# A change to a kernel

A Trainium2 kernel in raw Bass. Each change is traced through the code before it is run; then its result is given, and at the end why.

## The inputs

From the reference program:

~~~python
kernel_name = 'mk_macaron_d2_jaxref_r8_e247c4'
~~~

The reference program's inputs, by name, type and shape:

~~~text
L0_attn_x: float32 [4, 1024, 128]
L0_attn_router_w: float32 [128, 4]
L0_attn_in_w: float32 [4, 128, 772]
L0_attn_conv_w: float32 [4, 512, 4]
L0_attn_conv_b: float32 [4, 512]
L0_attn_dt_bias: float32 [4, 4]
L0_attn_A_log: float32 [4, 4]
L0_attn_D_skip: float32 [4, 4]
L0_attn_norm_w: float32 [4, 256]
L0_attn_out_w: float32 [4, 256, 128]
L0_ffn_w1s: float32 [128, 512]
L0_ffn_w2s: float32 [128, 512]
L0_ffn_w3s: float32 [512, 128]
L0_ffn_W1: float32 [8, 128, 512]
L0_ffn_W2: float32 [8, 128, 512]
L0_ffn_W3: float32 [8, 512, 128]
L0_ffn_Wg: float32 [128, 8]
L1_attn_w_q: float32 [16, 128]
L1_attn_b_q: float32 [16]
L1_attn_w_k: float32 [16, 128]
L1_attn_b_k: float32 [16]
L1_ffn_W1: float32 [8, 128, 512]
L1_ffn_b1: float32 [8, 512]
L1_ffn_W2: float32 [8, 512, 128]
L1_ffn_b2: float32 [8, 128]
L1_ffn_Wg: float32 [128, 8]
L1_ffn_bg: float32 [8]
~~~

## The kernel

This version passes the check below. Parts that the changes do not touch are left out, as marked.

~~~python
import numpy as np
import concourse.bass as bass
from concourse import mybir
from contextlib import ExitStack
F32 = mybir.dt.float32
BF16 = mybir.dt.bfloat16
I32 = mybir.dt.int32
U32 = mybir.dt.uint32
ALU = mybir.AluOpType
ACT = mybir.ActivationFunctionType
AX = mybir.AxisListType
ds = bass.ds
STAGES = ("ffn0", "mamba", "ffn0", "ffn1", "attn", "ffn1")
P = 128
D = 128
BATCH, SEQ = 4, 1024
TOK = BATCH * SEQ
NT = TOK // P
# ... lines 19 to 24 left out
ME, MH = 4, 4
ZW, CW = 256, 512
HD = ZW // MH
MEH = ME * MH
# ... lines 29 to 31 left out
LEAD = 4
class Signal:
    def __init__(self, nc, ctx, name, unit=1, lead=LEAD):
        self.sem = ctx.enter_context(nc.semaphore(name))
        self.unit = unit
        self.base = self.lead = lead * unit
    def at(self, n):
        return n * self.unit + self.base
    def close(self, total):
        self.base += total * self.unit
class Bench:
# ... lines 43 to 51 left out
    def counter(self, name, unit=1, lead=LEAD):
        if name not in self.counters:
            self.counters[name] = Signal(self.nc, self.ctx, name, unit, lead)
            self.new.append(self.counters[name])
        return self.counters[name]
    def settle(self, eng):
        eng.sem_inc(self.counters["settled"].sem, 1)
    def start(self):
        if self.new:
            with self.nc.Block() as block:
                @block.sync
                def _(sp):
                    for s in self.new:
                        if s.lead:
                            sp.sem_inc(s.sem, s.lead)
# ... lines 67 to 87 left out
def rounds(eng, n, lag, ring, step, fetch=None):
    def fixed(t):
        return lambda behind: (t - behind, (t - behind) % ring, (t - behind) // ring) if 0 <= t - behind < n else None
    full = (n - lag) // ring
    for t in range(lag):
        step(fixed(t), lambda behind: fetch(t, 1, behind)[0])
    with eng.Fori(0, full) as i:
        held = {}
        def ahead(q):
            def expert(behind):
                if behind not in held:
                    held[behind] = fetch(i * ring + lag, ring, behind)
                return held[behind][q]
            return expert
        for q in range(ring):
            step(lambda behind: (i * ring + (lag + q - behind), (lag + q - behind) % ring,
                                 i + (lag + q - behind) // ring), ahead(q))
    for t in range(lag + full * ring, n + lag):
        step(fixed(t), lambda behind: fetch(t, 1, behind)[0])
def weave(eng, groups, units, ahead, behind, step):
    def fixed(t):
        return lambda d: divmod(t + d, units) if 0 <= t + d < groups * units else None
    for t in range(-ahead, behind):
        step(fixed(t))
    with eng.Fori(0, groups - 1) as g:
        for u in range(behind, units + behind):
            step(lambda d: (g + (u + d) // units, (u + d) % units))
    for t in range((groups - 1) * units + behind, groups * units + behind):
        step(fixed(t))
def prepare(k, router, nr, loads, keep_rows):
    with ExitStack() as stack:
        back = k.scope(stack)("back", [P, NG, k.pending, GRP, D]) if k.pending else None
        normalised(k, back, router, nr, loads, keep_rows)
def normalised(k, back, router, nr, loads, keep_rows):
    nc = k.nc
    top, x, xn = k.pending, k.x, k.xn
    k.pending = 0
    weights_in = k.counter("weights_in", 16)
    var_ready, rstd_ready, xn_ready = (k.counter(n) for n in ("prep_var_ready", "prep_rstd_ready", "prep_xn_ready"))
    own, pool_own = k.counter("prep_vector_step"), k.counter("prep_pool_step")
    transposed, xt_copied, routed, logits_kept = (
        k.counter(n) for n in ("prep_transposed", "prep_xt_copied", "prep_routed", "prep_logits_kept"))
    stored = k.counter("prep_stored", 16)
# ... lines 131 to 135 left out
    with nc.Block() as block:
        @block.vector
        def _(dve):
            V = nc.vector
            def statistics(g):
                r = g % 2
                take_back(k, dve, g, top, back, returned)
                for j in range(GRP):
                    ins = V.bn_stats(stat[:, r, j, :], x[:, (g * GRP + j) * D:(g * GRP + j + 1) * D])
# ... lines 145 to 149 left out
            def normalise(g):
                r = g % 2
                dve.wait_ge(rstd_ready.sem, rstd_ready.at(g + 1))
                for j in range(GRP):
                    t = g * GRP + j
                    ins = V.tensor_scalar(xn[:, t, :], x[:, t * D:(t + 1) * D],
# ... lines 156 to 173 left out
        def _(sp):
# ... lines 175 to 177 left out
            if keep_rows:
                for g in range(NG):
                    sp.wait_ge(xn_ready.sem, xn_ready.at(g + 1))
                    sp.dma_start(rows[:, g * GRP:(g + 1) * GRP, :], xn[:, g * GRP:(g + 1) * GRP, :]).then_inc(stored.sem, 16)
                sp.wait_ge(stored.sem, stored.at(NG))
# ... lines 183 to 225 left out
    if keep_rows:
        stored.close(NG)
    close_back(k, top, returned)
def back_counters(k):
    k.first_added, k.added = k.counter("back_first_added"), k.counter("back_added")
    return [k.counter(f"back_returned{g}", 16) for g in range(NG)]
def bring_back(k, sp, top, back, returned):
    if not top:
        return
    kept = k.y_rows[0:TOK * top, :].rearrange("(p c t) d -> p c t d", p=P, c=top)
    for g in range(NG):
        for c in range(top):
            sp.dma_start(back[:, g, c], kept[:, c, g * GRP:(g + 1) * GRP, :]).then_inc(returned[g].sem, 16)
def take_back(k, dve, g, top, back, returned):
    if not top:
        return
    V = k.nc.vector
    dve.wait_ge(returned[g].sem, returned[g].at(top))
    if top == 1:
        xg = k.x[:, g * GRP * D:(g + 1) * GRP * D]
# ... lines 246 to 249 left out
    for c in range(top):
        for j in range(GRP):
            t = g * GRP + j
            xt = k.x[:, t * D:(t + 1) * D]
# ... lines 254 to 266 left out
def route(k, top, slots, alone):
    nc = k.nc
    own = k.counter("route_vector_step")
    marks, counted = k.counter("route_marks_ready"), k.counter("route_counted")
    weights, expd = k.counter("route_difference_ready"), k.counter("route_exp_done")
# ... lines 272 to 278 left out
    V = nc.vector
    k.start()
    with nc.Block() as block:
        @block.vector
        def _(dve):
            do = Chain(dve, own)
            logit, eq, sel = L3, r3[4], [r3[0], r3[1]]
            for c in range(top):
                do(V.tensor_reduce(k.best[:, c, :], logit, AX.X, ALU.max))
                do(V.tensor_tensor(eq, logit, bcast(k.best[:, c, :], 2, NE), ALU.is_equal))
                do(V.tensor_tensor(eq, eq, bcast(k.falling[:, :], 1, NT), ALU.mult))
                do(V.tensor_reduce(k.small[:, 0:NT], eq, AX.X, ALU.max))
                do(V.tensor_tensor(sel[c], eq, bcast(k.small[:, 0:NT], 2, NE), ALU.is_equal))
# ... lines 292 to 326 left out
            do(V.tensor_scalar(k.erow[:, 0:slots], k.iota[:, 0:slots], k.e8[:, 1, 1:2], None, ALU.is_ge))
            for e in range(2, NE):
                do(V.scalar_tensor_tensor(k.erow[:, 0:slots], k.iota[:, 0:slots], k.e8[:, 1, e:e + 1],
                                          k.erow[:, 0:slots], ALU.is_ge, ALU.add))
            for shift in range(4):
                do(V.tensor_copy(k.slot_expert[:, shift, shift:shift + slots], k.erow[:, 0:slots]))
            if alone:
                with dve.Fori(0, NB // 2) as i:
                    for r in range(2):
                        place_vector(k, dve, i * 2 + r, r, slots, top)
                place_end(k, dve, NB, slots, top)
            k.route_steps = do.n
        @block.scalar
        def _(act):
            if top == 2:
                act.wait_ge(weights.sem, weights.at(1))
                nc.scalar.activation(k.small[:, 0:NT], k.small[:, 0:NT], ACT.Exp).then_inc(expd.sem, 1)
        @block.tensor
        def _(pe):
            pe.wait_ge(marks.sem, marks.at(1))
            nc.tensor.matmul(ps_rank, k.before[:, :], k.marks[:, :], start=True, stop=True)
            nc.tensor.matmul(ps_cnt, k.ones_bf[:, :], k.marks[:, :], start=True, stop=True).then_inc(counted.sem, 1)
            if alone:
                open_table(k, slots)
                with pe.Fori(0, NB // 2) as i:
                    for r in range(2):
                        place_tensor(k, pe, i * 2 + r, r, slots)
    own.close(k.route_steps)
    marks.close(1)
    counted.close(1)
    if top == 2:
        weights.close(1)
        expd.close(1)
    if alone:
        close_places(k, NB, top)
def place_counters(k):
    k.onehot, k.placed, k.place_own = (k.counter(f"place_{n}") for n in ("onehot_ready", "done", "step"))
def close_places(k, batches, top):
    k.onehot.close(batches)
    k.placed.close(batches)
    k.place_own.close(5 if top == 1 else 8)
def place_vector(k, dve, n, r, slots, top):
    V = k.nc.vector
    dve.wait_ge(k.placed.sem, k.placed.at(n - 1))
    for j in range(GRP):
        t = n * GRP + j
        V.tensor_scalar(k.oh_lane[:, r, j, :], k.iota_bf[:, 0:P], k.lo[:, ds(t, 1)], None, ALU.is_equal)
        V.tensor_scalar(k.oh_slot[:, r, j, 0:slots], k.iota_bf[:, 0:slots], k.hi[:, ds(t, 1)],
                        k.lane[:, top - 1:top], ALU.is_equal, ALU.mult)
        ins = V.tensor_scalar(k.oh_slot[:, r, j, slots:2 * slots], k.iota_bf[:, 0:slots], k.hi[:, ds(t, 1)],
                              k.tile_of[:, ds(t, 1)], ALU.is_equal, ALU.mult)
    ins.then_inc(k.onehot.sem, 1)
def place_end(k, dve, batches, slots, top):
    V, table, own = k.nc.vector, k.ps[:, 6, 0:2 * slots], k.place_own
    do = Chain(dve, own)
# ... lines 382 to 388 stand in the diff
        do(V.tensor_scalar(i, second, float(2 * NT - 1), None, ALU.add))
        do(V.tensor_single_scalar(i, i, NT - 1, ALU.bitwise_and))
        do(V.tensor_copy(tf, i))
        do(V.scalar_tensor_tensor(k.slot_token[:, 0:slots], f, 0.5, tf, ALU.mult, ALU.add))
    do(V.scalar_tensor_tensor(f, second, -1.0, f, ALU.add, ALU.add))
    if top == 1:
        do(V.tensor_scalar(k.slot_token[:, 0:slots], f, 0.0, None, ALU.max))
    do(V.tensor_tensor(k.slot_row[:, 0:slots], f, z, ALU.add))
def open_table(k, slots):
    k.nc.tensor.matmul(k.ps[:, 6, 0:2 * slots], k.ones_bf[:, :], k.zeros_bf[:, 0:2 * slots], start=True,
                       stop=False, skip_group_check=True)
def place_tensor(k, pe, n, r, slots):
    pe.wait_ge(k.onehot.sem, k.onehot.at(n + 1))
    for j in range(GRP):
        ins = k.nc.tensor.matmul(k.ps[:, 6, 0:2 * slots], k.oh_lane[:, r, j, :], k.oh_slot[:, r, j, 0:2 * slots],
                                 start=False, stop=False, skip_group_check=True)
    ins.then_inc(k.placed.sem, 1)
def shared(k, slots):
    nc = k.nc
    place_counters(k)
    up, acted, ready, down_done, added = (k.counter(f"shared_{n}") for n in ("up", "acted", "inner_ready", "down", "added"))
    w12, w3 = k.w12[:, NE, :], k.w3[:, NE]
    h1, h2, py = k.ps[:, 0:2, :], k.ps[:, 2:4, :], k.ps[:, 4:6, :]
    NU = NG * FB
    k.start()
    with nc.Block() as block:
        @block.tensor
        def _(pe):
            def up_block(g, b):
                u, r = g * FB + b, b % 2
                pe.wait_ge(ready.sem, ready.at(u - 1))
                nc.tensor.matmul(h1[:, r, :], w12[:, b * P:(b + 1) * P], k.xnT[:, ds(g * GRP * P, GRP * P)],
                                 start=True, stop=True)
                nc.tensor.matmul(h2[:, r, :], w12[:, FF + b * P:FF + (b + 1) * P],
                                 k.xnT[:, ds(g * GRP * P, GRP * P)], start=True, stop=True).then_inc(up.sem, 1)
            def down_group(g, r):
                pe.wait_ge(ready.sem, ready.at((g + 1) * FB))
                pe.wait_ge(added.sem, added.at(g - 1))
                for j in range(GRP):
                    for b in range(FB):
                        ins = nc.tensor.matmul(py[:, r, j * P:(j + 1) * P], k.inner[:, r, b, j * P:(j + 1) * P],
                                               w3[:, b, :], start=(b == 0), stop=(b == FB - 1))
                ins.then_inc(down_done.sem, 1)
            def up_group(g, r, i):
                for b in range(FB):
                    up_block(g, b)
            def down(g, r, i):
                place_tensor(k, pe, g, r, slots)
                down_group(g, r)
            open_table(k, slots)
            in_turn(pe, NG, up_group, down)
        @block.scalar
        def _(act):
            with act.Fori(0, NG) as g:
                for b in range(FB):
                    u = g * FB + b
                    act.wait_ge(up.sem, up.at(u + 1))
                    act.wait_ge(ready.sem, ready.at(u - 1))
                    nc.scalar.activation(k.gl[:, b % 2, :], h1[:, b % 2, :], ACT.Gelu).then_inc(acted.sem, 1)
        @block.vector
        def _(dve):
            def inner(g, r):
                dve.wait_ge(down_done.sem, down_done.at(g - 1))
                for b in range(FB):
                    u = g * FB + b
                    dve.wait_ge(acted.sem, acted.at(u + 1))
                    nc.vector.tensor_tensor(k.inner[:, r, b, :], k.gl[:, b % 2, :], h2[:, b % 2, :],
                                            ALU.mult).then_inc(ready.sem, 1)
            def add(g, r):
                dve.wait_ge(down_done.sem, down_done.at(g + 1))
                xg = k.x[:, ds(g * GRP * D, GRP * D)]
                nc.vector.scalar_tensor_tensor(xg, py[:, r, :], 0.5, xg, ALU.mult, ALU.add).then_inc(added.sem, 1)
            def ahead(g, r, i):
                inner(g, r)
                place_vector(k, dve, g, r, slots, 1)
            in_turn(dve, NG, ahead, lambda g, r, i: add(g, r))
            place_end(k, dve, NG, slots, 1)
            dve.wait_ge(added.sem, added.at(NG))
    for s in (up, acted, ready):
        s.close(NU)
    down_done.close(NG)
    close_places(k, NG, 1)
    added.close(NG)
def experts(k, top, slots):
    nc = k.nc
# ... lines 474 to 480 stand in the diff
    biased = k.counter("slot_biased")
    ps_t, py = k.ps[:, 0:2, 0:P], k.ps[:, 6:8, 0:D]
    h1, h2 = (k.ps[:, 2:4, :], k.ps[:, 4:6, :]) if top == 1 else (k.ps[:, 2:6, :], None)
    UPS = 2 if top == 1 else RING
# ... lines 485 to 491 stand in the diff
            _, held = nc.values_load_multi_w_load_instructions(
                k.slot_expert[0:1, shift, ds(t - behind + shift, count)], engines=(engine,), min_val=0, max_val=NE - 1,
                skip_runtime_bounds_check_because="the table counts the experts whose first slot lies before a slot")
            return held
        return fetch
    k.start()
    with nc.Block() as block:
        @block.gpsimd
        def _(pool):
            def gather(s):
                q = s % AHEAD
                if s >= AHEAD:
                    pool.wait_ge(transposed.sem, transposed.at(s - AHEAD + 1))
# ... lines 505 to 527 stand in the diff
                pe.wait_ge(gathered[q].sem, gathered[q].at(n + 1))
                pe.wait_ge(gT_ready.sem, gT_ready.at(s - 1))
                nc.tensor.transpose(ps_t[:, q % 2, :], k.rows_in[:, q, :], k.ident[:, :]).then_inc(transposed.sem, 1)
            def up(s, q, n):
                r, u = q % 2, q % UPS
                pe.wait_ge(gT_ready.sem, gT_ready.at(s + 1))
                pe.wait_ge(weights_ready.sem, weights_ready.at(s + 1))
                if top == 1:
                    pe.wait_ge(inner_ready.sem, inner_ready.at(s - 1))
                else:
                    pe.wait_ge(biased.sem, biased.at(s - 3))
                w = k.w_slot[:, r, :]
                for b in range(FB):
                    ins = nc.tensor.matmul(h1[:, u, b * P:(b + 1) * P], w[:, b * P:(b + 1) * P],
                                           k.gT[:, r, :], start=True, stop=True)
                if top == 1:
                    for b in range(FB):
                        ins = nc.tensor.matmul(h2[:, u, b * P:(b + 1) * P], w[:, FF + b * P:FF + (b + 1) * P],
                                               k.gT[:, r, :], start=True, stop=True)
                ins.then_inc(up_done.sem, 1)
            def down(s, q, n, e):
                pe.wait_ge(inner_ready.sem, inner_ready.at(s + 1))
                pe.wait_ge(y_ready.sem, y_ready.at(s - 1))
                for b in range(FB):
                    ins = nc.tensor.matmul(py[:, q % 2, :], k.inner_slot[:, q % RING, b * P:(b + 1) * P],
                                           w_dn[:, ds(e * (FB * D) + b * D, D)], start=(b == 0), stop=(b == FB - 1))
                ins.then_inc(down_done.sem, 1)
            def step(at, expert):
                if at(0):
                    turn(*at(0))
                if at(1):
                    up(*at(1))
                if at(3):
                    down(*at(3), expert(3))
            rounds(pe, slots, LAG, AHEAD, step, reader(mybir.EngineType.PE))
        @block.scalar
        def _(act):
            def weights(s, q, n, e):
                act.wait_ge(up_done.sem, up_done.at(s - 1))
                nc.scalar.copy(k.w_slot[:, q % 2, :], w_up[:, ds(e * wide, wide)]).then_inc(weights_ready.sem, 1)
            def rows(s, q, n):
                act.wait_ge(transposed.sem, transposed.at(s + 1))
                act.wait_ge(up_done.sem, up_done.at(s - 1))
                nc.scalar.copy(k.gT[:, q % 2, :], ps_t[:, q % 2, :]).then_inc(gT_ready.sem, 1)
            def gelu(s, q, n):
                act.wait_ge(up_done.sem, up_done.at(s + 1))
                act.wait_ge(inner_ready.sem, inner_ready.at(s - 1))
                nc.scalar.activation(k.gl[:, q % 2, :], h1[:, q % 2, :], ACT.Gelu).then_inc(act_done.sem, 1)
            def gelu_or_tanh(s, q, n, e):
                act.wait_ge(biased.sem, biased.at(s + 1))
                act.wait_ge(down_done.sem, down_done.at(s - 3))
                with act.If(e % 2 == 0):
                    nc.scalar.activation(k.inner_slot[:, q, :], k.hb[:, q, :], ACT.Gelu).then_inc(act_done.sem, 1)
                with act.Else():
                    nc.scalar.activation(k.inner_slot[:, q, :], k.hb[:, q, :], ACT.Tanh, scale=0.5).then_inc(act_done.sem, 1)
            def step(at, expert):
                if at(0) and top == 2:
                    weights(*at(0), expert(0))
                if at(0):
                    rows(*at(0))
                if at(1) and top == 1:
                    gelu(*at(1))
                elif at(1):
                    gelu_or_tanh(*at(1), expert(1))
            nc.scalar.activation(k.spare[:, 1:2], k.zero[:, 0:1], ACT.Gelu)
            rounds(act, slots, LAG, RING, step, reader(mybir.EngineType.Activation))
        @block.vector
        def _(dve):
            V = nc.vector
            def weights(s, q, n, e):
                dve.wait_ge(up_done.sem, up_done.at(s - 1))
                V.tensor_copy(k.w_slot[:, q % 2, 0:wide], w_up[:, ds(e * wide, wide)]).then_inc(weights_ready.sem, 1)
            def gated(s, q, n):
                dve.wait_ge(act_done.sem, act_done.at(s + 1))
                dve.wait_ge(down_done.sem, down_done.at(s - 3))
                V.tensor_tensor(k.inner_slot[:, q, :], k.gl[:, q % 2, :], h2[:, q % 2, :], ALU.mult
                                ).then_inc(inner_ready.sem, 1)
            def bias(s, q, n, e):
                dve.wait_ge(up_done.sem, up_done.at(s + 1))
                V.tensor_tensor(k.hb[:, q, :].rearrange("p (b t) -> p b t", b=FB),
                                h1[:, q, :].rearrange("p (b t) -> p b t", b=FB),
                                bcast(k.b1[:, ds(e * FB, FB)], 2, P), ALU.add).then_inc(biased.sem, 1)
            def silu(s, q, n, e):
                dve.wait_ge(act_done.sem, act_done.at(s + 1))
                dve.wait_ge(inner_ready.sem, inner_ready.at(s))
                with dve.If(e % 2 == 0):
                    dve.sem_inc(inner_ready.sem, 1)
                with dve.Else():
                    V.scalar_tensor_tensor(k.inner_slot[:, q, :], k.inner_slot[:, q, :], 1.0, k.hb[:, q, :],
# ... lines 617 to 627 stand in the diff
                if top == 1:
                    if at(0):
                        weights(*at(0), expert(0))
                    if at(2):
                        gated(*at(2))
                    if at(4):
                        output(*at(4))
                else:
                    if at(1):
                        bias(*at(1), expert(1))
                    if at(2):
# ... lines 639 to 646 stand in the diff
        biased.close(slots)
    for q in range(AHEAD):
        gathered[q].close((slots - q + AHEAD - 1) // AHEAD)
    for q in range(RING):
        stored[q].close((slots - q + RING - 1) // RING)
    k.pending = top
def attend(k, w):
    nc = k.nc
    QB = SEQ // P
    SCALE = float(QK) ** -0.5
    w_turned, w_ready = k.counter("attn_w_turned"), k.counter("attn_w_ready")
    projected, qk_ready = k.counter("attn_projected"), k.counter("attn_qk_ready")
    q_ready = k.counter("attn_queries_ready")
    scored, masked, maxed, expd, turned, pt_ready, mixed, added = (
        k.counter(f"attn_{n}") for n in ("scored", "masked", "max_ready", "exp_done", "probs_turned",
                                        "probsT_ready", "mixed", "added"))
    own = k.counter("attn_vector_step")
    with ExitStack() as stack:
        S = k.scope(stack)
        wqk, wT, bqk = S("wqk", [QK, 2, D]), S("wT", [P, 2, QK]), S("bqk", [QK, 2])
        qT, kT = S("qT", [QK, TOK]), S("kT", [QK, TOK])
        q_in = S("q_in", [QK, 2, P])
        v = k.xn
        probs, pT = S("probs", [P, 2, SEQ]), S("pT", [P, 2, SEQ])
        keep, fill = S("keep", [P, P]), S("fill", [P, P])
        top, nmax, total, inv = (S(n, [P, 2]) for n in ("top", "nmax", "total", "inv"))
        loads = [(wqk[:, 0, :], w["L1_attn_w_q"]), (wqk[:, 1, :], w["L1_attn_w_k"]),
                 (bqk[:, 0:1], w["L1_attn_b_q"].unsqueeze(1)), (bqk[:, 1:2], w["L1_attn_b_k"].unsqueeze(1))]
        prepare(k, None, 0, loads, False)
        ps_s = [k.ps[:, 2 * r:2 * r + 2, :].rearrange("p b n -> p (b n)") for r in range(2)]
        ps_t = k.ps[:, 4:6, :].rearrange("p b n -> p (b n)")
        ps_o = k.ps[:, 6:8, 0:D]
        ps_q = k.ps[:, 6:8, :]
        k.start()
        with nc.Block() as block:
            @block.gpsimd
            def _(pool):
                nc.gpsimd.affine_select(out=keep[:, :], in_=k.ones[:, :], compare_op=ALU.is_ge, fill=0.0, base=0,
                                        pattern=[[-1, P]], channel_multiplier=1).then_inc(w_turned.sem, 1)
                pool.wait_ge(w_turned.sem, w_turned.at(1))
                nc.gpsimd.tensor_scalar(fill[:, :], keep[:, :], -1.0, 10000.0 / SCALE, ALU.add, ALU.mult
                                        ).then_inc(w_turned.sem, 1)
            @block.tensor
            def _(pe):
                for i in range(2):
                    ins = nc.tensor.transpose(ps_t[:, i * QK:(i + 1) * QK], wqk[:, i, :], k.ident[0:QK, 0:QK])
                ins.then_inc(w_ready.sem, 1)
                pe.wait_ge(w_ready.sem, w_ready.at(2))
                with pe.Fori(0, NG) as g:
                    for i in range(2):
                        pe.wait_ge(qk_ready.sem, qk_ready.at(g * 2 + i - 1))
# ... lines 698 to 710 left out
        with nc.Block() as block:
            @block.gpsimd
            def _(pool):
# ... lines 714 to 718 left out
                def step(at):
                    if at(1):
                        queries(*at(1))
                weave(pool, BATCH, QB, 1, 2, step)
            @block.tensor
            def _(pe):
# ... lines 725 to 750 left out
                def step(at):
# ... lines 752 to 754 left out
                weave(pe, BATCH, QB, 1, 2, step)
            @block.scalar
            def _(act):
# ... lines 758 to 769 left out
                def step(at):
# ... lines 771 to 773 left out
                weave(act, BATCH, QB, 1, 2, step)
            @block.vector
            def _(dve):
# ... lines 777 to 789 left out
                def add(b, q):
# ... lines 791 to 794 left out
                    xt = k.x[:, ds(n * D, D)]
                    V.scalar_tensor_tensor(xt, ps_o[:, r, :], inv[:, r:r + 1], xt, ALU.mult, ALU.add
                                           ).then_inc(added.sem, 1)
                def step(at):
# ... lines 799 to 801 left out
                weave(dve, BATCH, QB, 1, 2, step)
# ... lines 803 to 810 left out
def mamba(k, w):
    nc = k.nc
    with ExitStack() as stack:
        S = k.scope(stack)
        m = Weights()
        m.win, m.wout, m.nw = S("win", [P, ME, ZW + CW + MH]), S("wout", [P, ME, 2, D]), S("nw", [P, ME * 2])
# ... lines 817 to 844 left out
def mamba_scalars(k, m, S):
# ... lines 846 to 849 left out
    parts_ready, rows_turned, rows_copied = (k.counter(f"scalars_{n}") for n in ("parts_ready", "rows_turned", "rows_copied"))
    consts, own, to_act, acted, a_ready, summed = (
        k.counter(f"scalars_{n}") for n in ("constants", "vector_step", "to_scalar", "scalar_step", "a_ready", "summed"))
# ... lines 853 to 856 left out
    with nc.Block() as block:
        @block.gpsimd
        def _(pool):
            G = nc.gpsimd
            do = Chain(pool, consts)
            do(G.affine_select(out=m.tri[:, :], in_=k.ones[:, :], compare_op=ALU.is_ge, fill=0.0, base=0,
                               pattern=[[1, P]], channel_multiplier=-1))
            do(G.tensor_copy(m.identb[:, :], k.ident[:, :]))
            do(G.memset(m.future[:, :, :], 0.0))
            do(G.affine_select(out=m.future[:, :, :], in_=m.future[:, :, :], compare_op=ALU.is_ge, fill=-1e30,
                               base=0, pattern=[[0, MH], [1, P]], channel_multiplier=-1))
            do(G.memset(m.pickA[:, :, :], 0.0))
            do(G.memset(m.pickQ[:, :, :], 0.0))
            for part in range(3):
                do(G.affine_select(out=m.pickA[:, :, :], in_=m.pickA[:, :, :], compare_op=ALU.not_equal, fill=1.0,
                                   base=-MEH * part, pattern=[[-1, MEH], [0, P]], channel_multiplier=1))
                pq = m.pickQ[:, :, :].rearrange("p e (h l) -> p e h l", h=MH)
                do(G.affine_select(out=pq, in_=pq, compare_op=ALU.not_equal, fill=1.0, base=-MEH * (3 + part),
                                   pattern=[[-MH, ME], [-1, MH], [0, P]], channel_multiplier=1))
            do(G.memset(m.keep[:, :], 1.0))
            do(G.memset(m.keep[:, :].rearrange("p (b g) -> p b g", b=BATCH)[:, :, 0:1], 0.0))
        @block.vector
        def _(dve):
            V = nc.vector
            do = Chain(dve, own)
            def on_scalar(step):
                dve.sem_inc(to_act.sem, 1)
                dve.wait_ge(acted.sem, acted.at(step))
# ... lines 885 to 897 left out
            do(V.tensor_scalar(z0[:, :], av[:, :], 0.0, None, ALU.is_equal))
# ... lines 899 to 923 left out
            dve.sem_inc(parts_ready.sem, 1)
# ... lines 925 to 983 left out
def mamba_groups(k, m, S):
# ... lines 985 to 988 left out
    AHEAD = 7
# ... lines 990 to 998 left out
    a = {n: k.counter(f"piece_{n}") for n in names}
    own, xc_ready = k.counter("piece_vector_step"), k.counter("group_xc_ready")
    names = ("x_turned", "cb", "exponent", "XB", "L", "M", "Xw", "y", "s", "carried", "state", "y2", "squared",
             "yT_turned", "yT", "out", "gain", "added")
    b = {n: k.counter(f"unit_{n}") for n in names}
    yown, gown, init = k.counter("unit_y_step"), k.counter("unit_gain_step"), k.counter("group_init")
    bankX, bankL, bankCB, bankY, bankS, bankYT, bankP, bankZ = (k.ps[:, i, :] for i in range(8))
    bankO = bankYT[:, ZW:ZW + D]
# ... lines 1007 to 1012 left out
    with nc.Block() as block:
        @block.tensor
        def _(pe):
# ... lines 1016 to 1077 left out
            def step(at):
                for stage, d in ((project, AHEAD), (open_unit, 1), (turn_unit, -1), (mix_unit, 0), (out_unit, -1)):
# ... lines 1080 to 1082 left out
            weave(pe, NG, NU, AHEAD, 1, step)
        @block.scalar
        def _(act):
# ... lines 1086 to 1122 left out
            def step(at):
                for stage, d in ((copy_piece, AHEAD), (open_unit, 1), (close_unit, -1), (tanh_piece, AHEAD - 1)):
# ... lines 1125 to 1127 left out
            weave(act, NG, NU, AHEAD, 1, step)
        @block.vector
        def _(dve):
# ... lines 1131 to 1173 left out
            def add(g, u):
# ... lines 1175 to 1178 left out
                xt = k.x[:, ds((g * GRP + j) * D, D)]
                inc(V.scalar_tensor_tensor(xt, bankO, gain[:, r:r + 1], xt, ALU.mult, ALU.add), b["added"])
            def step(at):
                for stage, d in ((convolve, AHEAD - 1), (gate_piece, AHEAD), (matrices, 1), (gated, 0), (add, -1)):
# ... lines 1183 to 1187 left out
            weave(dve, NG, NU, AHEAD, 1, step)
        @block.gpsimd
        def _(pool):
            G = nc.gpsimd
            def weigh(g, u):
# ... lines 1193 to 1197 left out
                inc(G.tensor_tensor(heads(Xw[:, r, :]), heads(XB[:, r, 0:ZW]),
                                    bcast(m.wst[:, ds((g * GRP + j) * MEH + e * MH, MH)], 2, HD), ALU.mult), b["Xw"])
            def carry(g, u):
                e, j = u // GRP, u % GRP
                n, r = g * NU + u, u % 2
                wait(pool, b["state"], n)
                k.settle(pool)
                inc(G.tensor_tensor(heads(carried[:, r, :]), heads(state[:, e, :]),
                                    bcast(m.cd[:, ds((g * GRP + j) * MEH + e * MH, MH)], 2, HD), ALU.mult), b["carried"])
            def normalise(g, u):
                e, j = u // GRP, u % GRP
                n, r = g * NU + u, u % 2
                wait(pool, b["squared"], n + 1)
                wait(pool, b["added"], n - 1)
                inc(G.tensor_tensor(rs[:, r:r + 1], ss[:, r:r + 1], k.eps[:, 0:1], ALU.add), gown)
                wait(pool, gown, n * 2 + 1)
                inc(G.tensor_tensor(rs[:, r:r + 1], rs[:, r:r + 1], k.minus_half[:, 0:1], ALU.pow), gown)
                wait(pool, gown, n * 2 + 2)
                k.settle(pool)
                inc(G.tensor_tensor(gain[:, r:r + 1], rs[:, r:r + 1], m.rout[:, ds((g * GRP + j) * ME + e, 1)],
                                    ALU.mult), b["gain"])
            def silu_piece(g, u):
                e, blk, r = u // GRP, u % GRP, u % 2
                n = g * NU + u
                wait(pool, a["tanh"], n + 1)
                inc(G.tensor_tensor(th[:, r, :], th[:, r, :], cv[:, blk, :], ALU.mult), a["half_silu"])
                wait(pool, a["half_silu"], n + 1)
                inc(G.tensor_tensor(xbc[:, e, blk, :], th[:, r, :], cv[:, blk, :], ALU.add), a["silu"])
            def step(at):
                for stage, d in ((carry, 0), (weigh, 1), (normalise, -1), (silu_piece, AHEAD - 2)):
                    if at(d):
                        stage(*at(d))
            wait(pool, init, 1)
            weave(pool, NG, NU, AHEAD, 1, step)
    for s in a.values():
        s.close(NG * NU)
    own.close(NG * NU * 4)
    xc_ready.close(NG)
    for s in b.values():
        s.close(NG * NU)
    yown.close(NG * NU * 2)
    gown.close(NG * NU * 2)
    init.close(1)
def setup(k, w):
    nc = k.nc
    k.counter("settled")
    loads, made, own = k.counter("setup_loads", 16), k.counter("setup_made"), k.counter("setup_step")
    S = k.sb
    k.x, k.xnT = S("x", [P, NT * D]), S("xnT", [P, TOK])
    k.xn = S("xn", [P, NT, D])
    k.stat, k.mv, k.rstd = S("stat", [P, 2, GRP, 6]), S("mv", [P, 2, GRP, 2]), S("rstd", [P, 2, GRP])
# ... lines 1249 to 1255 stand in the diff
    k.rt = [S(f"rt{i}", [P, NE * NT]) for i in range(5)]
    k.best, k.small, k.gate = S("best", [P, 2, NT]), S("small", [P, 2 * NT]), S("gate", [P, 2, NT])
    k.marks = S("marks", [P, NE * NT], BF16)
    k.n_int, k.e8 = S("n_int", [P, NE], I32), S("e8", [P, 3, NE])
    k.posf, k.pos, k.hi_int = S("posf", [P, 2 * NT]), S("pos", [P, 2 * NT], U32), S("hi_int", [P, SLOTS2 + 1], I32)
    k.hi, k.lo, k.erow = S("hi", [P, 2 * NT]), S("lo", [P, 2 * NT]), S("erow", [P, SLOTS2])
    k.slot_expert, k.slot_token = S("slot_expert", [P, 4, SLOTS2 + 5], I32), S("slot_token", [P, SLOTS2], U32)
    k.slot_row = S("slot_row", [P, SLOTS2], U32)
    k.oh_lane, k.oh_slot = S("oh_lane", [P, 2, GRP, P], BF16), S("oh_slot", [P, 2, GRP, 2 * SLOTS2], BF16)
    k.iota_bf = S("iota_bf", [P, P], BF16)
# ... lines 1266 to 1272 stand in the diff
        (k.wg1[:, :], w["L1_ffn_Wg"]),
        (k.bg[:, :], w["L1_ffn_bg"].unsqueeze(0).to_broadcast([P, NE])),
        (k.mw[:, 0:ME], w["L0_attn_router_w"]),
        (k.mw[:, ME:NM].rearrange("p (e h) -> p e h", e=ME), w["L0_attn_in_w"].rearrange("e d n -> d e n")[:, :, ZW + CW:]),
    ]
    k.start()
    with nc.Block() as block:
        @block.sync
        def _(sp):
            for dst, src in copies:
                sp.dma_start(dst, src, allow_slow_non_contiguous=True).then_inc(loads.sem, 16)
            sp.wait_ge(loads.sem, loads.at(len(copies)))
        @block.gpsimd
        def _(pool):
            G = nc.gpsimd
            do = Chain(pool, made)
            do(G.memset(k.ones[:, :], 1.0))
            do(G.affine_select(out=k.ident[:, :], in_=k.ones[:, :], compare_op=ALU.is_equal, fill=0.0, base=0,
                               pattern=[[1, P]], channel_multiplier=-1))
            do(G.affine_select(out=k.before[:, :], in_=k.ones[:, :], compare_op=ALU.is_gt, fill=0.0, base=0,
                               pattern=[[1, P]], channel_multiplier=-1))
            do(G.memset(k.zero[:, :], 0.0))
            do(G.memset(k.minus_half[:, :], -0.5))
            do(G.memset(k.eps[:, :], EPS))
            do(G.iota(k.iota[:, :], pattern=[[1, P]], base=0, channel_multiplier=0, allow_small_or_imprecise_dtypes=True))
            do(G.tensor_copy(k.iota_bf[:, :], k.iota[:, :]))
# ... lines 1299 to 1304 stand in the diff
        def _(dve):
            V = nc.vector
            do = Chain(dve, own)
            do(V.memset(k.ones_bf[:, :], 1.0))
            do(V.memset(k.zeros_bf[:, :], 0.0))
            do(V.memset(k.carry[:, :], 1.0))
            do(V.memset(k.carry[:, :].rearrange("p (e t) -> p e t", e=NE)[:, :, 0:1], 0.0))
def store(k, S, out):
    nc = k.nc
    top = k.pending
    returned = back_counters(k)
    back = S("back", [P, NG, top, GRP, D])
    out_stored = k.counter("output_stored", 16)
    by_group = out.rearrange("b t d -> (b t) d").rearrange("(g j p) d -> p g j d", p=P, j=GRP)
    k.start()
    with nc.Block() as block:
        @block.vector
        def _(dve):
            for g in range(NG):
                take_back(k, dve, g, top, back, returned)
        @block.sync
        def _(sp):
            bring_back(k, sp, top, back, returned)
            for g in range(NG):
                sp.wait_ge(k.added.sem, k.added.at(g + 1))
# ... lines 1330 to 1336 stand in the diff
    with ExitStack() as ctx:
        k = Bench(nc, ctx)
        setup(k, w)
        for stage in STAGES:
            {"ffn0": ffn0, "ffn1": ffn1, "attn": attend, "mamba": mamba}[stage](k, w)
        with ExitStack() as stack:
            store(k, k.scope(stack), out)
def ffn0(k, w):
    with ExitStack() as stack:
        S = k.scope(stack)
        k.w12, k.w3 = S("w12", [P, NE + 1, 2 * FF]), S("w3", [P, NE + 1, FB, D])
        k.gl, k.inner = S("gl", [P, 2, GRP * P]), S("inner", [P, 2, FB, GRP * P])
        k.rows_in, k.gT, k.w_slot = S("rows_in", [P, 8, D]), S("gT", [P, 2, P]), S("w_slot", [P, 2, 2 * FF])
        k.inner_slot, k.y = S("inner_slot", [P, 4, FF]), S("y", [P, 4, D])
        loads = [
            (k.w12[:, NE, 0:FF], w["L0_ffn_w1s"]),
            (k.w12[:, NE, FF:2 * FF], w["L0_ffn_w2s"]),
            (k.w3[:, NE], w["L0_ffn_w3s"].rearrange("(b p) d -> p b d", p=P)),
            (k.w12[:, 0:NE, 0:FF], w["L0_ffn_W1"].rearrange("e d f -> d e f")),
            (k.w12[:, 0:NE, FF:2 * FF], w["L0_ffn_W2"].rearrange("e d f -> d e f")),
            (k.w3[:, 0:NE].rearrange("p e b d -> p (e b) d"), w["L0_ffn_W3"].rearrange("e (b p) d -> p (e b) d", p=P)),
        ]
        prepare(k, k.wg0[:, :], NE, loads, True)
        route(k, 1, SLOTS1, False)
        shared(k, SLOTS1)
        experts(k, 1, SLOTS1)
def ffn1(k, w):
    nc = k.nc
    done = k.counter("router_biased")
    with ExitStack() as stack:
        S = k.scope(stack)
        k.w1, k.w2 = S("w1", [P, NE, FF]), S("w2", [P, NE, FB, D])
        k.b1, k.b2 = S("b1", [P, NE * FB]), S("b2", [P, NE * D])
        k.rows_in, k.gT, k.w_slot = S("rows_in", [P, 8, D]), S("gT", [P, 2, P]), S("w_slot", [P, 2, FF])
        k.inner_slot, k.hb, k.y = S("inner_slot", [P, 4, FF]), S("hb", [P, 4, FF]), S("y", [P, 4, D])
        loads = [
            (k.w1[:, :, :], w["L1_ffn_W1"].rearrange("e d f -> d e f")),
            (k.b2[:, :], w["L1_ffn_b2"].rearrange("e d -> (e d)").unsqueeze(0).to_broadcast([P, NE * D])),
            (k.w2[:, :].rearrange("p e b d -> p (e b) d"), w["L1_ffn_W2"].rearrange("e (b p) d -> p (e b) d", p=P)),
            (k.b1[:, :], w["L1_ffn_b1"].rearrange("e (b p) -> p (e b)", p=P)),
        ]
        prepare(k, k.wg1[:, :], NE, loads, True)
        k.start()
        with nc.Block() as block:
            @block.vector
            def _(dve):
                l3 = k.logits[:, 0:NT * NE].rearrange("p (t e) -> p t e", e=NE)
                nc.vector.tensor_tensor(l3, l3, bcast(k.bg[:, :], 1, NT), ALU.add).then_inc(done.sem, 1)
                for e in range(1, NE, 2):
                    nc.vector.tensor_scalar(k.w2[:, e], k.w2[:, e], 0.5, None, ALU.mult).then_inc(done.sem, 1)
                dve.wait_ge(done.sem, done.at(1 + NE // 2))
        done.close(1 + NE // 2)
        route(k, 2, SLOTS2, True)
        experts(k, 2, SLOTS2)
# ... lines 1391 to 1394 left out
def kernel(**inputs):
# ... lines 1396 to 1401 left out
    for name in _INS:
        a = _np.ascontiguousarray(inputs[name])
        arrays[f"in_{name}"] = a
        w[name] = nc.dram_tensor(f"in_{name}", a.shape, _mybir.dt.from_np(a.dtype), kind="ExternalInput").ap()
    out = nc.dram_tensor("out_x", (BATCH, SEQ, D), _mybir.dt.float32, kind="ExternalOutput").ap()
# ... lines 1407 to 1409 left out
~~~

## The check

Each version is built for the chip and then run in the instruction-level simulator with its race detector on. The run must end, and the outputs must be finite and agree with the reference within bounds. A version can fail by a data race, a semaphore race, a deadlock, NaN or inf, wrong values, a read of memory that it has not written, or a refusal by the build. The simulator fills memory that was never written with NaN and refuses most reads of bytes that still belong to an earlier tile.

## Change 1, to the kernel above

~~~diff
--- before.py
+++ after.py
@@ -382,7 +382,7 @@
     first, second = table[:, 0:slots], table[:, slots:2 * slots]
     f, z = k.erow[:, 0:slots], k.rt[4][:, 0:slots]
     dve.wait_ge(k.placed.sem, k.placed.at(batches))
-    do(V.tensor_scalar(z, second, 0.0, NOBODY, ALU.is_equal, ALU.mult))
+    do(V.tensor_scalar(z, second, 0.0, k.nobody[:, top - 1:top], ALU.is_equal, ALU.mult))
     do(V.tensor_copy(f, first))
     if top == 2:
         i, tf = k.hi_int[:, 0:slots], k.rt[3][:, 0:slots]
@@ -474,7 +474,6 @@
     RING, LAG, AHEAD = 4, 4, 8
     gathered = [k.counter(f"slot_gathered{r}", 16, lead=0) for r in range(AHEAD)]
     stored = [k.counter(f"slot_stored{r}", 16, lead=0) for r in range(RING)]
-    y_freed = k.counter("slot_y_freed")
     weights_ready, transposed, gT_ready, up_done, act_done, inner_ready, down_done, y_ready = (
         k.counter(f"slot_{n}") for n in ("weights_ready", "transposed", "gT_ready", "up_done",
                                          "act_done", "inner_ready", "down_done", "y_ready"))
@@ -485,7 +484,7 @@
     wide = 2 * FF if top == 1 else FF
     w_up = (k.w12 if top == 1 else k.w1)[:, :, :].rearrange("p e n -> p (e n)")
     w_dn = (k.w3 if top == 1 else k.w2)[:, :, :, :].rearrange("p e b d -> p (e b d)")
-    kept = k.y_rows[0:TOK * top, :]
+    kept = k.y_rows[:, :]
     def reader(engine):
         def fetch(t, count, behind):
             shift = behind % 4
@@ -505,23 +504,17 @@
                 nc.gpsimd.indirect_dma_start(k.rows_in[:, q, :], None, k.xn_rows[:, :],
                                              bass.IndirectOffsetOnAxis(ap=k.slot_token[:, s:s + 1], axis=0)
                                              ).then_inc(gathered[q].sem, 16)
-            def free(s):
-                pool.wait_ge(stored[s % RING].sem, stored[s % RING].at(s // RING + 1))
-                pool.sem_inc(y_freed.sem, 1)
             def scatter(s):
                 pool.wait_ge(y_ready.sem, y_ready.at(s + 1))
                 nc.gpsimd.indirect_dma_start(kept, bass.IndirectOffsetOnAxis(ap=k.slot_row[:, s:s + 1], axis=0),
-                                             k.y[:, s % RING, :], None, bounds_check=TOK * top - 1, oob_is_err=False
-                                             ).then_inc(stored[s % RING].sem, 16)
+                                             k.y[:, s % RING, :], None).then_inc(stored[s % RING].sem, 16)
             for t in range(slots + AHEAD):
                 if t < slots:
                     gather(t)
                 if t >= AHEAD:
                     scatter(t - AHEAD)
-                if t >= AHEAD + 2:
-                    free(t - AHEAD - 2)
-            free(slots - 2)
-            free(slots - 1)
+            for q in range(RING):
+                pool.wait_ge(stored[q].sem, stored[q].at((slots - q + RING - 1) // RING))
         @block.tensor
         def _(pe):
             def turn(s, q, n):
@@ -617,11 +610,13 @@
                                            ALU.add, ALU.mult).then_inc(inner_ready.sem, 1)
             def output(s, q, n):
                 dve.wait_ge(down_done.sem, down_done.at(s + 1))
-                dve.wait_ge(y_freed.sem, y_freed.at(s - 3))
+                if not isinstance(n, int) or n:
+                    dve.wait_ge(stored[q].sem, stored[q].at(n))
                 V.tensor_copy(k.y[:, q, :], py[:, q % 2, :]).then_inc(y_ready.sem, 1)
             def output_biased(s, q, n, e):
                 dve.wait_ge(down_done.sem, down_done.at(s + 1))
-                dve.wait_ge(y_freed.sem, y_freed.at(s - 3))
+                if not isinstance(n, int) or n:
+                    dve.wait_ge(stored[q].sem, stored[q].at(n))
                 V.tensor_tensor(k.y[:, q, :], py[:, q % 2, :], k.b2[:, ds(e * D, D)], ALU.add
                                 ).then_inc(y_ready.sem, 1)
             def step(at, expert):
@@ -639,8 +634,8 @@
                         silu(*at(2), expert(2))
                     if at(4):
                         output_biased(*at(4), expert(4))
-            rounds(dve, slots, LAG, RING, step, reader(mybir.EngineType.DVE))
-    for s in (y_freed, transposed, gT_ready, up_done, act_done, inner_ready, down_done, y_ready):
+            rounds(dve, slots, AHEAD, RING, step, reader(mybir.EngineType.DVE))
+    for s in (transposed, gT_ready, up_done, act_done, inner_ready, down_done, y_ready):
         s.close(slots)
     weights_ready.close(slots)
     if top == 2:
@@ -1249,7 +1244,7 @@
     k.logits = S("logits", [P, NT * NM])
     k.ident, k.ones, k.zero = S("ident", [P, P]), S("ones", [P, P]), S("zero", [P, 1])
     k.ones_bf, k.zeros_bf, k.before = S("ones_bf", [P, P], BF16), S("zeros_bf", [P, 2 * SLOTS2], BF16), S("before", [P, P], BF16)
-    k.iota, k.lane, k.tile_of = S("iota", [P, P]), S("lane", [P, 2]), S("tile_of", [P, 2 * NT])
+    k.nobody, k.iota, k.lane, k.tile_of = S("nobody", [P, 2]), S("iota", [P, P]), S("lane", [P, 2]), S("tile_of", [P, 2 * NT])
     k.falling, k.carry, k.minus_half = S("falling", [P, NE]), S("carry", [P, NE * NT]), S("minus_half", [P, GRP])
     k.mw = S("mw", [P, NM])
     k.spare, k.eps = S("spare", [P, 4]), S("eps", [P, GRP])
@@ -1266,7 +1261,7 @@
     k.wg0, k.wg1, k.bg = S("wg0", [P, NE]), S("wg1", [P, NE]), S("bg", [P, NE])
     k.ps = k.ctx.enter_context(nc.psum_tensor("ps", [P, 8, 512], F32))
     k.xn_rows = nc.dram_tensor("xn_rows", [TOK, D], F32, kind="Internal").ap()
-    k.y_rows = nc.dram_tensor("y_rows", [2 * TOK, D], F32, kind="Internal").ap()
+    k.y_rows = nc.dram_tensor("y_rows", [2 * TOK + P, D], F32, kind="Internal").ap()
     copies = [
         (k.x[:, :].rearrange("p (t d) -> p t d", t=NT), w["L0_attn_x"].rearrange("b (t p) d -> p (b t) d", p=P)),
         (k.wg0[:, :], w["L0_ffn_Wg"]),
@@ -1299,6 +1294,8 @@
             for top in (1, 2):
                 do(G.iota(k.lane[:, top - 1:top], pattern=[[1, 1]], base=0, channel_multiplier=NT * top,
                           allow_small_or_imprecise_dtypes=True))
+                do(G.iota(k.nobody[:, top - 1:top], pattern=[[1, 1]], base=TOK * top + 1, channel_multiplier=1,
+                          allow_small_or_imprecise_dtypes=True))
             do(G.iota(k.tile_of[:, :], pattern=[[1, 2 * NT]], base=1, channel_multiplier=0, allow_small_or_imprecise_dtypes=True))
             do(G.iota(k.falling[:, :], pattern=[[-1, NE]], base=NE, channel_multiplier=0, allow_small_or_imprecise_dtypes=True))
         @block.vector
@@ -1330,7 +1327,6 @@
                 sp.dma_start(by_group[:, g], k.x[:, g * GRP * D:(g + 1) * GRP * D].rearrange("p (j d) -> p j d", j=GRP)
                              ).then_inc(out_stored.sem, 16)
             sp.wait_ge(out_stored.sem, out_stored.at(NG))
-NOBODY = 65536.0
 SLOTS1 = (TOK + NE * (P - 1)) // P
 SLOTS2 = (2 * TOK + NE * (P - 1)) // P
 def macaron(nc, w, out):
~~~

### Trace

1. Hunks in order.
   - `place_end`: the immediate `NOBODY` becomes the per-partition scalar `k.nobody[:, top - 1:top]`. It touches z, and through it `slot_row`.
   - `experts`, counters: `y_freed` is removed.
   - `kept`: it becomes all of `k.y_rows`.
   - Pool block: `free` goes, `bounds_check` and `oob_is_err` go, and a closing wait on each `stored[q]` is added.
   - DVE `output` and `output_biased`: the wait on `y_freed` becomes a wait on `stored[q]`, skipped at integer n = 0.
   - DVE `rounds`: lag 4 becomes `AHEAD` = 8, and the close list loses `y_freed`.
   - `setup`: a new `k.nobody` [P, 2], `y_rows` gets P more rows, and two iotas are added.
   - `NOBODY` is deleted.

2. Value of `slot_row` for an empty slot lane. The table gives first = 0 and second = 0. Then z = 1 * nobody, f = 0, and `f = (second - 1) + f` = -1. `nobody` has base `TOK * top + 1` and channel_multiplier 1.
   - top 1: row = -1 + 4097 + p = 4096 + p.
   - top 2: row = -1 + 8193 + p = 8192 + p, at most 8319.
   - `y_rows` now has 8192 + 128 = 8320 rows, so the largest index is the last row. The integers are exact in fp32.
   - For a filled lane second >= 1, so z = 0 and the row is as before.

3. Is the new operand legal? `second` is the only tensor input from PSUM, and `k.nobody` is a [P, 1] fp32 scalar in SBUF. `place_vector` already gives `tensor_scalar` an SBUF pointer as second scalar. Pointer scalars do not count against the one-PSUM-input rule for VectorE. The output z is in SBUF. The new iotas write fp32 on GpSimd in SBUF, like the neighbouring `k.lane` iota.

4. Is `k.nobody` written before its first read? Both columns are written by `do(...)` in the setup block, with `tile_of` and `falling` after them on the same Chain. The read comes in a later block, after `shared` has waited on `placed`. `k.lane` is made in the same place and consumed earlier. Growth in SBUF is 8 bytes per partition before padding, which is small.

5. Can `kept` without bounds leave the tensor? Step 2 gives 8319 < 8320. For top 1 the dump rows 4096 to 4223 lie inside the area that top 2 uses later. `bring_back` reads `k.y_rows[0:TOK * top, :]`, so after top 1 only rows 0 to 4095 are read. After top 2 every row 0 to 8191 has been scattered anew, one row per token and choice. Junk never reaches x.

6. Waits lost with `free`. It waited on `stored` for each s and raised `y_freed`. It had two jobs: protecting `k.y[:, s % 4]` from being overwritten, and seeing all scatters finished before the block ended.
   - The second job is closed by `for q in range(RING): pool.wait_ge(stored[q].sem, stored[q].at((slots - q + RING - 1) // RING))`. These counts equal the totals that close each `stored[q]`.
   - The first job moves to DVE. Output of s = 4n + q waits for `stored[q].at(n)` = 16n + base, which is scatter s - 4, the previous user of the slot.

7. Can that wait pass early on mixed increments? Scatter s on `stored[q]` waits for `y_ready.at(s + 1)`, raised by output s, which itself waited for 16n. So at most one DMA per semaphore is in flight, and the full multiple of 16 means its data has landed. First trips: s = 0..3 have n = 0 and skip, and `k.y` has no earlier reader inside the block. s = 4 waits for 16 + base on `stored[0]`.

8. `rounds` with lag 8, ring 4. The prologue t = 0..7 is fixed; behind = 4 gives s = 0..3, n = 0, an integer, skipped. In the loop at i = 0, q = 0, behind 4 gives s = i * 4 + 4, slot 0, n = i + 1, so its wait is 16(i + 1) + base.
   - NE's line is left out. With the count symbolic, `full = (n - 8) // 4` and the loop ends at or before t = n - 1, so at(0) stays valid.
   - The tail starts at 8 + 4 * full. Outputs s = t - 4 run through s = n - 1 before t = n + 8, and `fixed` returns None after that.
   - The reader for behind 1 reads from `t - 1 + 1`, matching the copy at shift 1; behind 4 has shift 0. All slots are visited once.

9. Is there a cycle? At t the Pool does gather(t), which waits for transposed t - 7, then scatter(t - 8). Output s needs scatter s - 4, issued at t = s + 4, after gather(s + 4), which needs the turn of s - 4. That turn is long past. The old path needed free(s - 4) at t = s + 6, so the new one asks for less. Every remaining Pool wait looks backward, and the final waits follow all scatters.

10. Do two scatters now write the same DRAM rows? Scatter s and s + 1 are separated only by `y_ready`; neither waits for the other's `stored`. Lanes empty in both write row TOK * top + p twice. Wholly unused trailing slots make that certain where they exist. The Trainium skill's DMA page says two DMAs on one queue are not ordered, so by the hardware's rule this is an unordered write pair. Within one DMA the rows are distinct, since p differs.

11. What can the pair harm? No read touches rows at or above TOK * top before they are rewritten, and the closing `stored` waits separate the stages. Even before the change, consecutive scatters were in flight together with the same declared destination `kept`: scatter(s) preceded free(s - 2). The detector therefore does not object to the overlap of whole declared destinations. Whether it tracks each row actually written by an indirect DMA is not shown by the printed lines; if it does, the repeated dump rows are a data race in DRAM.

12. Weighing. Indices, bounds, semaphore counts, ring reuse and loop phases close. The one open fault is the unordered writing of dump rows by neighbouring scatters. It leaves values intact and counts only if the detector resolves scattered rows. The riskiest new access is that scatter into `TOK * top + p`. `bring_back` reading only `k.y_rows[0:TOK * top, :]` closes its effect on values, though not its ordering. The forecast is a narrow pass, with a DRAM data race as the alternative.

Verdict before the run: it passes the check (chance of passing: 56 in 100).

### Result

The version failed with a data race.

~~~text
RaceCondition: Single-core race (core 0)
WRITE(y_rows) without proper synchronization with prior op WRITE(y_rows) that updates slot_stored3 to 144, but this WRITE only waited on slot_stored3 >= 128. Both are SDMA packets (numbered per (queue, engine) ring, over the whole run, in the order their producers registered them): prior is packet #74 on SWDGE queue 0 (qPoolDynamic) engine 6; current is packet #75 on SWDGE queue 0 (qPoolDynamic) engine 6: same ring (engine 6), but no packet from #74 up to (not including) #75 carries DMB or WB, and a bit on the later packet itself orders nothing before it. Remedy: DMB or WB on the earlier packe [cut]
Prior Instruction I-1437 :  PL DMACopy out=[dt.float32@y_rows_set:[[128, 8320], [1, 128]]] in=[dt.float32@y_1_set+384:[[512, 128], [1, 128]], dt.uint32@slot_row_set+35:[[71, 128], [1, 1]], R[Pool_last_index_1435]] queue=qPoolDynamic mode=Copy oob_is_err=True cce_op=AluOpType.bypass single_packet=False ant_dge_precooked=False  update:S[slot_stored3]+=16
Current Instruction I-1441 :  PL DMACopy out=[dt.float32@y_rows_set:[[128, 8320], [1, 128]]] in=[dt.float32@y_1_set:[[512, 128], [1, 128]], dt.uint32@slot_row_set+36:[[71, 128], [1, 1]], R[Pool_last_index_1439]] queue=qPoolDynamic mode=Copy oob_is_err=True cce_op=AluOpType.bypass single_packet=False ant_dge_precooked=False  update:S[slot_stored0]+=16
~~~

## Trying a fix

Step 10 found it. `slot_stored3` to 144 is scatter 35; prior packet #74 and current #75 are scatters 35 and 36, repeating dump rows `TOK * top + p`. Message cut at its remedy. Giving each slot its own dump rows cures both tops without restoring the bounds check.

~~~diff
--- before.py
+++ after.py
@@ -383,5 +383,5 @@
     f, z = k.erow[:, 0:slots], k.rt[4][:, 0:slots]
     dve.wait_ge(k.placed.sem, k.placed.at(batches))
-    do(V.tensor_scalar(z, second, 0.0, k.nobody[:, top - 1:top], ALU.is_equal, ALU.mult))
+    do(V.scalar_tensor_tensor(z, second, 0.0, k.nobody[:, 0:slots], ALU.is_equal, ALU.mult))
     do(V.tensor_copy(f, first))
     if top == 2:
@@ -1245,5 +1245,5 @@
     k.ident, k.ones, k.zero = S("ident", [P, P]), S("ones", [P, P]), S("zero", [P, 1])
     k.ones_bf, k.zeros_bf, k.before = S("ones_bf", [P, P], BF16), S("zeros_bf", [P, 2 * SLOTS2], BF16), S("before", [P, P], BF16)
-    k.nobody, k.iota, k.lane, k.tile_of = S("nobody", [P, 2]), S("iota", [P, P]), S("lane", [P, 2]), S("tile_of", [P, 2 * NT])
+    k.nobody, k.iota, k.lane, k.tile_of = S("nobody", [P, SLOTS2]), S("iota", [P, P]), S("lane", [P, 2]), S("tile_of", [P, 2 * NT])
     k.falling, k.carry, k.minus_half = S("falling", [P, NE]), S("carry", [P, NE * NT]), S("minus_half", [P, GRP])
     k.mw = S("mw", [P, NM])
@@ -1262,5 +1262,5 @@
     k.ps = k.ctx.enter_context(nc.psum_tensor("ps", [P, 8, 512], F32))
     k.xn_rows = nc.dram_tensor("xn_rows", [TOK, D], F32, kind="Internal").ap()
-    k.y_rows = nc.dram_tensor("y_rows", [2 * TOK + P, D], F32, kind="Internal").ap()
+    k.y_rows = nc.dram_tensor("y_rows", [2 * TOK + P * SLOTS2, D], F32, kind="Internal").ap()
     copies = [
         (k.x[:, :].rearrange("p (t d) -> p t d", t=NT), w["L0_attn_x"].rearrange("b (t p) d -> p (b t) d", p=P)),
@@ -1295,6 +1295,6 @@
                 do(G.iota(k.lane[:, top - 1:top], pattern=[[1, 1]], base=0, channel_multiplier=NT * top,
                           allow_small_or_imprecise_dtypes=True))
-                do(G.iota(k.nobody[:, top - 1:top], pattern=[[1, 1]], base=TOK * top + 1, channel_multiplier=1,
-                          allow_small_or_imprecise_dtypes=True))
+            do(G.iota(k.nobody[:, :], pattern=[[P, SLOTS2]], base=2 * TOK + 1, channel_multiplier=1,
+                      allow_small_or_imprecise_dtypes=True))
             do(G.iota(k.tile_of[:, :], pattern=[[1, 2 * NT]], base=1, channel_multiplier=0, allow_small_or_imprecise_dtypes=True))
             do(G.iota(k.falling[:, :], pattern=[[-1, NE]], base=NE, channel_multiplier=0, allow_small_or_imprecise_dtypes=True))
~~~

An empty lane p of slot s now gets row `2 * TOK + P * s + p`, distinct within a stage and outside every row that `bring_back` reads. With 71 slots the largest index is 17279 of 17280 rows, exact in fp32. The new operand is in SBUF, so only `second` comes from PSUM. The table adds 276 bytes per partition over [P, 2]; space in the left-out stages and a hidden second fault are the remaining risks. A pass is likely. Chance of passing: 88 in 100.

The patched version passed the check.

The passing run confirms the cause: with a row of its own for each slot and lane, the write race is gone, and no second fault shows; the patched version was not run on a chip. The patch cures the fault and adds no order, so scatters still overlap. It gives up the compact dump area: `y_rows` grows from 8320 to 17280 rows, and both tops now dump at or above row `2 * TOK`. The four hunks ran together.

## Why change 1 failed

The deciding rule is in the message and agrees with the Trainium skill's DMA page: within one ring a later write is not ordered after an earlier write. The page adds that nothing is ordered across engines. Before the change, `NOBODY` with `bounds_check=TOK * top - 1, oob_is_err=False` dropped the empty lanes, so overlapping scatters shared no row.

On a chip (not run) the order would be just as open, but `bring_back` reads only `kept` rows below `TOK * top`, and top 2 rewrites the lower dump rows after the closing waits. The output would be unharmed.

The trace in hindsight. Step 11 set aside what step 10 had found with "The detector therefore does not object to the overlap of whole declared destinations", and left row tracking as unknown.

The printed code answered that question. The passing kernel already had consecutive scatters in flight with the same declared `kept`. A detector working on whole declared destinations would have reported them, so the pass pointed to tracking of the rows really written, with dropped lanes writing none. Under that reading the repeated dump rows are a race. The patched version bears it out: its scatters still overlap on one declared destination, and it passes.

The message's pitch of 71 for `slot_row` later gives NE = 8, so `SLOTS1` is 39, and 39 × 128 − 4096 = 896 lanes are empty at top 1, wherever they lie.

Step 12 let unharmed values speak for a pass, although the check fails any data race. Steps 2, 6 and 7, on the row arithmetic and the `stored` waits, hold.

To carry over. When dropped out-of-bounds scatter lanes are redirected to real dump rows, check that no two scatters that can be in flight together write the same row, even if nobody reads it.
